# A change to a kernel

A Trainium2 kernel in raw Bass. Each change is traced through the code before it is run; then its result is given, and at the end why.

## The kernel

This version passes the check below.

~~~python
import concourse.bass as bass
from concourse import mybir
from contextlib import ExitStack
def dlrm_tower(nc, dense_ctx, ids, tables, w_top1, b_top1, w_top2, b_top2, w_top3, out):
    fp32 = mybir.dt.float32
    f32r = mybir.dt.float32r
    fp16 = mybir.dt.float16
    i32 = mybir.dt.int32
    ALU = mybir.AluOpType
    ACT = mybir.ActivationFunctionType
    P = 128
    BATCH, NF = ids.shape
    D = tables[0].shape[1]
    ND = dense_ctx.shape[1]
    H1 = w_top1.shape[1]
    H2 = w_top2.shape[1]
    T = 4
    MACRO = T * P
    HALF = MACRO // 2
    NM = BATCH // MACRO
    NJ = NF - 1
    NPAIR = NF * NJ // 2
    KZ = NPAIR + ND + 1
    ZC = [(c, min(P, KZ - c)) for c in range(0, KZ, P)]
    ROW = 32
    S = P // ROW
    GT = P // S
    GB = 4
    NQ = GT // GB
    ONEHOT = [10, 15, 20, 11, 21, 18, 26]
    IDS_RUNS = [(0, 3), (3, 5), (5, 7)]
    NO = len(ONEHOT)
    KT = 8
    RP = tables[ONEHOT[0]].shape[0] // KT
    BATCHES = [[0, 1, 2, 3], [5, 6, 7, 8], [12, 13, 16, 17], [22, 23, 24, 25], [4, 9, 14, 19]]
    SLOT = {f: n for n, f in enumerate(f for b in BATCHES for f in b)}
    NG = len(SLOT)
    NB = len(BATCHES)
    NS = 2
    ZB = [list(range(j, min(j + 4, NJ))) for j in range(0, NJ, 4)]
    NZ = len(ZB) + len(ZC)
    H1C = H1 // P
    H2C = H2 // P
    NH = H1C + H2C + 1
    U = 2 * NO
    U0 = NO + NO // 2
    MLP = {0: [[("pairs", 0), ("pairs", 1)], [("pairs", 2)], [("hidden1", 0)]],
           1: [[("hidden1", n)] for n in range(1, H1C)],
           2: [[("hidden2", n)] for n in range(H2C)] + [[("score", 0)]]}
    TURN = [[("turn", n) for n in range(b, min(b + 2, len(ZB)))] for b in range(0, len(ZB), 2)]
    def stretch(units, others, rows):
        units, others, rows = list(units), list(others), list(rows)
        steps = []
        for kind in "OXOXRXRORRXRO":
            if kind == "O" and units:
                u = units.pop(0)
                steps += [("onehot", u), ("ids", u + 2)]
            if kind == "X" and others:
                steps += others.pop(0)
            if kind == "R" and rows:
                steps.append(rows.pop(0))
        return steps
    def macro_steps(mlp_before, after):
        steps = []
        for t in range(T):
            steps += [("dots", t, q) for q in range(NQ)]
            units = range(U0 + t * U // T, U0 + (t + 1) * U // T)
            last = 2 * U if after else U
            others = TURN if t == T - 1 else (MLP[t] if mlp_before else [])
            rows = [("rows", t + 1, b) for b in range(NB)] if t + 1 < T or after else []
            steps += [x for x in stretch([u for u in units if u < last], others, rows)
                      if x[0] != "ids" or x[1] < last]
        return steps
    class Phase:
        def __init__(self, steps, before=None):
            self.steps, self.before = steps, before
            self.use, self.full = {}, {}
            for step in steps:
                if step[0] in ("rows", "onehot"):
                    if step[0] == "rows":
                        self.full[step] = len(self.full)
                    self.use[step] = len(self.use)
        def first_use(self, m):
            return len(PRO.use) + len(FIRST.use) * m if self is not PRO else 0
        def bank(self, step):
            return (self.first_use(0) + self.use[step]) % 2
        def free(self, m, step):
            return self.first_use(m) + self.use[step] - 1
        def filled(self, m, step):
            first = len(PRO.full) + len(FIRST.full) * m if self is not PRO else 0
            return first + self.full[step] + 1
        def out(self, m, step):
            if step in self.use:
                return self.first_use(m) + self.use[step] + 1
            _, t, b = step
            earlier = ("rows", t + T, b)
            return self.first_use(m) - len(self.before.use) + self.before.use[earlier] + 1
        def for_dve(self):
            steps = [("columns", U)] if self is PRO else [("ids16", 0)]
            for step in self.steps:
                if step[0] == "onehot":
                    if self is not LAST or step[1] + 1 < U:
                        steps.append(("columns", step[1] + 1))
                elif step == ("dots", 1, NQ - 1):
                    steps += [step, ("ids16", 1)]
                elif step[0] != "ids" and step[0] != "rows":
                    steps.append(step)
            return [x for x in steps if x[0] != "ids16" or self is not LAST]
    pro = [("ids", U), ("ids", U + 1)]
    for n in range(U0):
        pro += [("onehot", U + n), ("ids", U + n + 2)]
        if U0 - n <= NB:
            pro.append(("rows", T, NB - U0 + n))
    PRO = Phase(pro)
    FIRST = Phase(macro_steps(False, True), PRO)
    BODY = Phase(macro_steps(True, True), FIRST)
    LAST = Phase(macro_steps(True, False), BODY)
    TAIL = [step for n in range(3) for chunk in MLP[n] for step in chunk]
    assert len(FIRST.use) == len(BODY.use) and len(FIRST.use) % 2 == 0 and len(FIRST.full) == len(BODY.full)
    ctx = ExitStack()
    with ctx:
        def sb(name, shape, dt):
            return ctx.enter_context(nc.sbuf_tensor(name, shape, dt))
        def sem(name):
            return ctx.enter_context(nc.semaphore(name))
        ids_sb = sb("ids_sb", [P, NM * T, NF], i32)
        ids_now = sb("ids_now", [P, NS, NF], i32)
        ids16 = sb("ids16", [P, T, NO], fp16)
        idsb = sb("idsb", [P, 2, HALF], fp16)
        rowid = sb("rowid", [P, KT], fp32)
        ident = sb("ident", [P, P], fp32)
        ident16 = sb("ident16", [P, P], fp16)
        emb = sb("emb", [P, NS, NG, D], fp32)
        emb_t = sb("emb_t", [D, T, P, ROW], fp32)
        tab_hi = sb("tab_hi", [P, NO, KT, D], f32r)
        tab_lo = sb("tab_lo", [P, NO, KT, D], f32r)
        onehot = sb("onehot", [P, KT, HALF], f32r)
        dots = sb("dots", [P, NJ * T * GT], fp32)
        dots_v = dots[:, :].rearrange("p (j g) -> p j g", j=NJ)
        z = sb("z", [P, S, KZ], fp32)
        z_t = sb("z_t", [P, len(ZC), MACRO], fp32)
        h1 = sb("h1", [P, H1C, MACRO], fp32)
        w1 = sb("w1", [P, len(ZC), H1], fp32)
        w2 = sb("w2", [P, H1C, H2], fp32)
        w3 = sb("w3", [P, H2C], fp32)
        b2 = sb("b2", [P, H2C], fp32)
        start = sb("start", [P, 1], fp32)
        h2 = z_t[:, 0:H2C, :]
        y = z_t[0:1, len(ZC) - 1, :]
        NRAW = 3
        raw = [dots[0:RP, n * KT * D:(n + 1) * KT * D] for n in range(NRAW)]
        turned = [ctx.enter_context(nc.psum_tensor(f"turned{n}", [P, 512], fp32)) for n in range(2)]
        dot_ps = [ctx.enter_context(nc.psum_tensor(f"dot_ps{n}", [P, 512], fp32)) for n in range(2)]
        z_ps = [ctx.enter_context(nc.psum_tensor(f"z_ps{n}", [P, 512], fp32)) for n in range(2)]
        ids_ps = ctx.enter_context(nc.psum_tensor("ids_ps", [P, HALF], fp32))
        h_ps0 = ctx.enter_context(nc.psum_tensor("h_ps", [P, 512], fp32))
        h_ps = [h_ps0, z_ps[1]]
        ids_in = sem("ids_in")
        weights_in = sem("weights_in")
        dense_in = sem("dense_in")
        raw_in = [sem(f"raw_in{n}") for n in range(NRAW)]
        hi_done = sem("hi_done")
        lo_done = sem("lo_done")
        ident_zero = sem("ident_zero")
        ident_done = sem("ident_done")
        ident16_done = sem("ident16_done")
        rowid_done = sem("rowid_done")
        pads_done = sem("pads_done")
        ones_done = sem("ones_done")
        ids16_done = sem("ids16_done")
        tile_open = [sem(f"tile_open{n}") for n in range(NS)]
        gathered = [[sem(f"gathered{n}_{b}") for b in range(NB)] for n in range(NS)]
        rows_full = sem("rows_full")
        ids_full = sem("ids_full")
        ids_out = sem("ids_out")
        turned_out = sem("turned_out")
        onehot_full = sem("onehot_full")
        onehot_used = sem("onehot_used")
        dot_full = sem("dot_full")
        dot_out = [sem("dot_out_dve"), sem("dot_out_act")]
        z_full = sem("z_full")
        z_out = sem("z_out")
        h_full = sem("h_full")
        h_out = sem("h_out")
        y_sent = sem("y_sent")
        block = ctx.enter_context(nc.Block())
        def wait(engine, semaphore, count):
            if not isinstance(count, int) or count > 0:
                engine.wait_ge(semaphore, count)
        def hidden_use(step):
            return {"hidden1": 0, "hidden2": H1C, "score": H1C + H2C}[step[0]] + step[1]
        def batch_view(ap, feats):
            step = feats[1] - feats[0]
            if feats[-1] - feats[0] == step * (len(feats) - 1):
                return ap[:, feats[0]:feats[-1] + 1:step, :]
            jump = feats[2] - feats[0]
            return ap[:, feats[0]:feats[0] + 2 * jump, :].rearrange("d (a b) p -> d a b p", a=2)[:, :, 0:2, :]
        def own_dots(t, q, s):
            rows = slice(ROW * s, ROW * (s + 1))
            g0 = t * GT + q * GB
            return (dots_v[rows, :, g0:g0 + GB].rearrange("p j g -> p g j"),
                    dot_ps[q % 2][rows, 0:GB * S * NJ].rearrange("p (g c) -> p g c", g=GB)[:, :, s * NJ:(s + 1) * NJ])
        @block.sync
        def _(sp):
            sp.dma_start(ids_sb[:, :, :].rearrange("p (m t) f -> p m (t f)", t=T),
                         ids.rearrange("(m p t) f -> p m (t f)", m=NM, t=T)).then_inc(ids_in, 16)
            for n, f in enumerate(ONEHOT):
                wait(sp, lo_done, n - NRAW + 1)
                for p0, p1 in ((0, RP // 16 * 16), (RP // 16 * 16, RP)):
                    sp.dma_start(raw[n % NRAW][p0:p1, :],
                                 tables[f].rearrange("(p k) d -> p (k d)", k=KT)[p0:p1, :]).then_inc(raw_in[n % NRAW], 16)
            dense_v = dense_ctx.rearrange("(m g s t) c -> m t g s c", m=NM, s=S, t=T)
            def dense(m):
                wait(sp, z_full, NZ * m)
                for t in range(T):
                    sp.dma_start(z[t * GT:(t + 1) * GT, :, NPAIR:NPAIR + ND], dense_v[m, t]).then_inc(dense_in, 16)
            dense(0)
            for m in range(NM):
                if m + 1 < NM:
                    dense(m + 1)
                sp.wait_ge(h_out, NH * (m + 1))
                sp.dma_start(out[m * MACRO:(m + 1) * MACRO, :].rearrange("n o -> o n"), y[:, :]).then_inc(y_sent, 16)
            sp.wait_ge(y_sent, 16 * (NM + 1))
        @block.gpsimd
        def _(pool):
            nc.gpsimd.iota(rowid[0:RP, :], [[1, KT]], base=0, channel_multiplier=KT,
                           allow_small_or_imprecise_dtypes=True).then_inc(rowid_done, 1)
            pool.wait_ge(ident_zero, 1)
            nc.gpsimd.affine_select(out=ident[:, :], in_=ident[:, :], compare_op=ALU.not_equal, fill=1.0, base=0,
                                    pattern=[[-1, P]], channel_multiplier=1).then_inc(ident_done, 1)
            with pool.Fori(1, NM * T // NS + 1) as opened:
                for slot in range(NS):
                    pool.wait_ge(ids_in, 16)
                    pool.wait_ge(tile_open[slot], opened)
                    for b, feats in enumerate(BATCHES):
                        for f in feats:
                            nc.gpsimd.indirect_dma_start(
                                out=emb[:, slot, SLOT[f], :], out_offset=None, in_=tables[f],
                                in_offset=bass.IndirectOffsetOnAxis(ap=ids_now[:, slot, f:f + 1], axis=0),
                            ).then_inc(gathered[slot][b], 16)
        @block.tensor
        def _(pe):
            def spread_ids(ph, m, step):
                u = step[1]
                half, n = u // NO % 2, u % NO
                if n == 0:
                    pe.wait_ge(ids16_done, 2 * m + u // NO + 1)
                wait(pe, ids_out, U * m + u)
                for t in range(2):
                    last = nc.tensor.matmul(ids_ps[:, t * P:(t + 1) * P],
                                            ids16[:, 2 * half + t, n:n + 1].to_broadcast([P, P]), ident16[:, :],
                                            start=True, stop=True)
                last.then_inc(ids_full, 1)
            def onehot_unit(ph, m, step):
                u = step[1]
                n = u % NO
                bank = turned[ph.bank(step)]
                if ph is PRO and u < U + NO:
                    pe.wait_ge(hi_done, n + 1)
                    pe.wait_ge(lo_done, n + 1)
                wait(pe, turned_out, ph.free(m, step))
                for k in range(KT):
                    pe.wait_ge(onehot_full, KT * (U * m + u) + k + 1)
                    nc.tensor.matmul(bank[:, 0:HALF], tab_hi[0:RP, n, k, :], onehot[0:RP, k, :],
                                     start=(k == 0), stop=False)
                    nc.tensor.matmul(bank[:, 0:HALF], tab_lo[0:RP, n, k, :], onehot[0:RP, k, :],
                                     start=False, stop=(k == KT - 1)).then_inc(onehot_used, 1)
            def turn_rows(ph, m, step):
                _, t, b = step
                feats = BATCHES[b]
                pe.wait_ge(gathered[t % NS][b], 16 * len(feats) * (T // NS * m + t // NS + 1))
                wait(pe, turned_out, ph.free(m, step))
                for q, f in enumerate(feats):
                    last = nc.tensor.transpose(turned[ph.bank(step)][:, q * P:(q + 1) * P],
                                               emb[:, t % NS, SLOT[f], :], ident[:, :])
                last.then_inc(rows_full, 1)
            def dots_bank(ph, m, step):
                _, t, q = step
                if q == 0:
                    pe.wait_ge(turned_out, ph.out(m, ("rows", t, NB - 1)))
                for n in range(2):
                    wait(pe, dot_out[n], T * NQ * m + NQ * t + q - 1)
                for g in range(GB):
                    at = (q * GB + g) * S
                    four = emb_t[:, t, at:at + S, :]
                    last = nc.tensor.matmul(
                        dot_ps[q % 2][:, g * S * NJ:(g + 1) * S * NJ].rearrange("p (s j) -> p s j", j=NJ),
                        four.rearrange("d s f -> d (s f)"), four[:, :, 1:NF], start=True, stop=True)
                last.then_inc(dot_full, 1)
            def turn_dots(m, step):
                kind, n = step
                use = n if kind == "turn" else len(ZB) + n
                bank = z_ps[use % 2]
                if step == ("turn", 0):
                    for half in range(2):
                        pe.wait_ge(dot_out[half], T * NQ * (m + 1))
                if step == ("pairs", 0):
                    pe.wait_ge(z_out, NZ * m + len(ZB))
                    pe.wait_ge(dense_in, 16 * T * (m + 1))
                wait(pe, z_out, NZ * m + use - 1)
                if kind == "turn":
                    for q, j in enumerate(ZB[n]):
                        last = nc.tensor.transpose(bank[:, q * P:(q + 1) * P], dots_v[:, j, :], ident[:, :])
                else:
                    c, w = ZC[n]
                    for s in range(S):
                        last = nc.tensor.transpose(bank[0:w, s * P:(s + 1) * P], z[:, s, c:c + w], ident[:, :])
                last.then_inc(z_full, 1)
            def mlp(m, step):
                kind, n = step
                bank = h_ps[hidden_use(step) % 2]
                if step == ("hidden1", 0):
                    pe.wait_ge(z_out, NZ * (m + 1))
                if kind != "hidden1" or n >= 2:
                    pe.wait_ge(h_out, NH * m + {"hidden1": n - 1, "hidden2": H1C, "score": H1C + H2C}[kind])
                if kind == "hidden1":
                    for c, (_, w) in enumerate(ZC):
                        last = nc.tensor.matmul(bank[:, :], w1[0:w, c, n * P:(n + 1) * P], z_t[0:w, c, :],
                                                start=(c == 0), stop=(c == len(ZC) - 1))
                elif kind == "hidden2":
                    for c in range(H1C):
                        last = nc.tensor.matmul(bank[:, :], w2[:, c, n * P:(n + 1) * P], h1[:, c, :],
                                                start=(c == 0), stop=(c == H1C - 1))
                else:
                    for c in range(H2C):
                        last = nc.tensor.matmul(bank[0:1, :], w3[:, c:c + 1], h2[:, c, :],
                                                start=(c == 0), stop=(c == H2C - 1))
                last.then_inc(h_full, 1)
            def run(ph, m):
                for step in ph.steps:
                    if step[0] == "ids":
                        spread_ids(ph, m, step)
                    elif step[0] == "onehot":
                        onehot_unit(ph, m, step)
                    elif step[0] == "rows":
                        turn_rows(ph, m, step)
                    elif step[0] == "dots":
                        dots_bank(ph, m, step)
                    elif step[0] == "turn":
                        turn_dots(m, step)
                    elif step[0] == "pairs":
                        turn_dots(m - 1, step)
                    else:
                        mlp(m - 1, step)
            pe.wait_ge(ident16_done, 1)
            pe.wait_ge(ident_done, 1)
            run(PRO, -1)
            pe.wait_ge(pads_done, 1)
            run(FIRST, 0)
            pe.wait_ge(weights_in, 16 * 7)
            pe.wait_ge(ones_done, 1)
            with pe.Fori(1, NM - 1) as m:
                run(BODY, m)
            run(LAST, NM - 1)
            for step in TAIL:
                if step[0] == "pairs":
                    turn_dots(NM - 1, step)
                else:
                    mlp(NM - 1, step)
        @block.scalar
        def _(act):
            for c, (c0, w) in enumerate(ZC):
                rows = min(w, NPAIR + ND - c0)
                act.dma_start(w1[0:rows, c, :], w_top1[c0:c0 + rows, :]).then_inc(weights_in, 16)
            act.dma_start(w1[ZC[-1][1] - 1:ZC[-1][1], len(ZC) - 1, :],
                          b_top1.rearrange("(o h) -> o h", o=1)).then_inc(weights_in, 16)
            act.dma_start(w2[:, :, :], w_top2.rearrange("(c p) h -> p c h", p=P)).then_inc(weights_in, 16)
            with nc.allow_non_contiguous_dma(reason="512 single words, once"):
                act.dma_start(w3[:, :], w_top3.rearrange("(c p) o -> p (c o)", p=P)).then_inc(weights_in, 16)
                act.dma_start(b2[:, :], b_top2.rearrange("(c p) -> p c", p=P)).then_inc(weights_in, 16)
            def table_high(n):
                act.wait_ge(raw_in[n % NRAW], 32 * (n // NRAW + 1))
                nc.scalar.copy(tab_hi[0:RP, n, :, :], raw[n % NRAW].rearrange("p (k d) -> p k d", k=KT)
                               ).then_inc(hi_done, 1)
            def copy_ids(ph, m, step):
                u = step[1]
                if ph is PRO and u < U + NO:
                    table_high(u - U)
                act.wait_ge(ids_full, U * m + u + 1)
                if ph is not PRO or u >= U + 2:
                    act.wait_ge(onehot_full, KT * (U * m + u - 1))
                nc.scalar.copy(idsb[:, u % 2, :], ids_ps[:, :]).then_inc(ids_out, 1)
            def onehot_out(ph, m, step):
                u = step[1]
                half, n = u // NO % 2, u % NO
                act.wait_ge(onehot_used, KT * (U * m + u + 1))
                nc.scalar.copy(emb_t[:, 2 * half:2 * half + 2, :, ONEHOT[n]],
                               turned[ph.bank(step)][:, 0:HALF].rearrange("d (t p) -> d t p", t=2)
                               ).then_inc(turned_out, 1)
            def rows_out(ph, m, step):
                _, t, b = step
                feats = BATCHES[b]
                act.wait_ge(rows_full, ph.filled(m, step))
                dst = batch_view(emb_t[:, t % T, :, :].rearrange("d p f -> d f p"), feats)
                src = turned[ph.bank(step)][:, 0:len(feats) * P]
                if len(dst.shape) == 4:
                    src = src.rearrange("d (a b p) -> d a b p", a=2, b=2)
                else:
                    src = src.rearrange("d (q p) -> d q p", p=P)
                nc.scalar.copy(dst, src).then_inc(turned_out, 1)
            def dots_out(m, step):
                _, t, q = step
                act.wait_ge(dot_full, T * NQ * m + NQ * t + q + 1)
                for s in (2, 3):
                    last = nc.scalar.copy(*own_dots(t, q, s))
                last.then_inc(dot_out[1], 1)
            def mlp_out(m, step):
                kind, n = step
                bank = h_ps[hidden_use(step) % 2]
                act.wait_ge(h_full, NH * m + hidden_use(step) + 1)
                if kind == "hidden1":
                    nc.scalar.activation(h1[:, n, :], bank[:, :], ACT.Relu).then_inc(h_out, 1)
                elif kind == "hidden2":
                    nc.scalar.activation(h2[:, n, :], bank[:, :], ACT.Relu, bias=b2[:, n:n + 1]).then_inc(h_out, 1)
                else:
                    nc.scalar.copy(y.rearrange("o (g s t) -> o s t g", s=S, t=T),
                                   bank[0:1, :].rearrange("o (s t g) -> o s t g", s=S, t=T)).then_inc(h_out, 1)
            def run(ph, m):
                for step in ph.steps:
                    if step[0] == "ids":
                        copy_ids(ph, m, step)
                    elif step[0] == "onehot":
                        onehot_out(ph, m, step)
                    elif step[0] == "rows":
                        rows_out(ph, m, step)
                    elif step[0] == "dots":
                        dots_out(m, step)
                    elif step[0] in ("hidden1", "hidden2", "score"):
                        mlp_out(m - 1, step)
            run(PRO, -1)
            act.wait_ge(weights_in, 16 * 7)
            run(FIRST, 0)
            with act.Fori(1, NM - 1) as m:
                run(BODY, m)
            run(LAST, NM - 1)
            for step in TAIL:
                if step[0] != "pairs":
                    mlp_out(NM - 1, step)
        @block.vector
        def _(dve):
            def ids_for_tile(m, t):
                if isinstance(m, int) and T * m + t >= NM * T:
                    return
                nc.vector.tensor_copy(ids_now[:, t % NS, :],
                                      ids_sb[:, bass.ds(m * T + t, 1), :].rearrange("p m f -> p (m f)")
                                      ).then_inc(tile_open[t % NS], 1)
            def ids_to_fp16(m, half):
                for n0, n1 in IDS_RUNS:
                    f0, f1 = ONEHOT[n0], ONEHOT[n1 - 1]
                    last = nc.vector.tensor_copy(ids16[:, 2 * half:2 * half + 2, n0:n1],
                                                 ids_sb[:, bass.ds((m + 1) * T + 2 * half, 2),
                                                        f0:f1 + 1:ONEHOT[n0 + 1] - f0])
                last.then_inc(ids16_done, 1)
            def columns(ph, m, u):
                if ph is PRO and u < U + NO:
                    table_low(u - U)
                dve.wait_ge(ids_out, U * m + u + 1)
                for k in range(KT):
                    wait(dve, onehot_used, KT * (U * m + u - 1) + k + 1)
                    nc.vector.tensor_scalar(onehot[0:RP, k, :], idsb[0:RP, u % 2, :], rowid[0:RP, k:k + 1],
                                            None, ALU.is_equal).then_inc(onehot_full, 1)
            def dots_out(m, step):
                _, t, q = step
                dve.wait_ge(dot_full, T * NQ * m + NQ * t + q + 1)
                for s in (0, 1):
                    last = nc.vector.tensor_copy(*own_dots(t, q, s))
                last.then_inc(dot_out[0], 1)
                if q == 0:
                    ids_for_tile(m, t + NS)
            def turned_dots_out(m, step):
                kind, n = step
                if kind == "turn":
                    dve.wait_ge(z_full, NZ * m + n + 1)
                    for q, j in enumerate(ZB[n]):
                        off = j * (j + 1) // 2
                        last = nc.vector.tensor_copy(
                            z[:, :, off:off + j + 1],
                            z_ps[n % 2][:, q * P:(q + 1) * P].rearrange("g (s i) -> g s i", s=S)[:, :, 0:j + 1])
                    last.then_inc(z_out, 1)
                    return
                use = len(ZB) + n
                w = ZC[n][1]
                if n == len(ZC) - 1:
                    dve.wait_ge(y_sent, 16 * (m + 1))
                dve.wait_ge(z_full, NZ * m + use + 1)
                nc.vector.tensor_copy(z_t[0:w, n, :], z_ps[use % 2][0:w, :]).then_inc(z_out, 1)
            def table_low(n):
                dve.wait_ge(hi_done, n + 1)
                nc.vector.tensor_tensor(tab_lo[0:RP, n, :, :].rearrange("p k d -> p (k d)"), raw[n % NRAW],
                                        tab_hi[0:RP, n, :, :].rearrange("p k d -> p (k d)").bitcast(fp32),
                                        ALU.subtract).then_inc(lo_done, 1)
            def run(ph, m):
                for step in ph.for_dve():
                    if step[0] == "columns":
                        columns(ph, m, step[1])
                    elif step[0] == "ids16":
                        ids_to_fp16(m, step[1])
                    elif step[0] == "dots":
                        dots_out(m, step)
                    elif step[0] == "turn":
                        turned_dots_out(m, step)
                    elif step[0] == "pairs":
                        turned_dots_out(m - 1, step)
            nc.vector.memset(ident[:, :], 0.0).then_inc(ident_zero, 1)
            nc.vector.memset(start[:, :], 0.0).then_inc(y_sent, 16)
            dve.wait_ge(ids_in, 16)
            for t in range(NS):
                ids_for_tile(0, t)
            ids_to_fp16(-1, 0)
            ids_to_fp16(-1, 1)
            dve.wait_ge(ident_done, 1)
            nc.vector.tensor_copy(ident16[:, :], ident[:, :]).then_inc(ident16_done, 1)
            nc.vector.memset(z[:, :, KZ - 1:KZ], 1.0).then_inc(ones_done, 1)
            nc.vector.memset(emb_t[:, :, :, NF:ROW], 0.0).then_inc(pads_done, 1)
            dve.wait_ge(rowid_done, 1)
            run(PRO, -1)
            dve.wait_ge(lo_done, NO)
            run(FIRST, 0)
            with dve.Fori(1, NM - 1) as m:
                run(BODY, m)
            run(LAST, NM - 1)
            for step in TAIL:
                if step[0] == "pairs":
                    turned_dots_out(NM - 1, step)
_INS = ["dense_ctx", "ids"] + [f"tbl_{i}" for i in range(27)] + ["W_top1", "b_top1", "W_top2", "b_top2", "W_top3"]
def kernel(**inputs):
    import numpy as _np
    import concourse.bacc as _bacc
    from concourse import mybir as _mybir
    from concourse.bass_utils import run_bass_kernel_spmd as _run
    nc = _bacc.Bacc("TRN2", target_bir_lowering=False, num_devices=1)
    arrays, args = {}, {}
    for name in _INS:
        a = _np.ascontiguousarray(inputs[name])
        arrays[f"in_{name}_dram"] = a
        args[name] = nc.dram_tensor(f"in_{name}_dram", a.shape, _mybir.dt.from_np(a.dtype), kind="ExternalInput").ap()
    batch = inputs["ids"].shape[0]
    out = nc.dram_tensor("out_0_dram", (batch, 1), _mybir.dt.float32, kind="ExternalOutput").ap()
    dlrm_tower(nc, args["dense_ctx"], args["ids"], [args[f"tbl_{i}"] for i in range(27)],
               args["W_top1"], args["b_top1"], args["W_top2"], args["b_top2"], args["W_top3"], out)
    r = _run(nc, [arrays], core_ids=[0])
    return r.results[0]["out_0_dram"]
~~~

## The check

Each version is built for the chip and then run in the instruction-level simulator with its race detector on. The run must end, and the outputs must be finite and agree with the reference within bounds. A version can fail by a data race, a semaphore race, a deadlock, NaN or inf, wrong values, a read of memory that it has not written, or a refusal by the build. The simulator fills memory that was never written with NaN and refuses most reads of bytes that still belong to an earlier tile.

## Change 1, to the kernel above

~~~diff
--- before.py
+++ after.py
@@ -38,27 +38,33 @@
     NB = len(BATCHES)
     NS = 2
     ZB = [list(range(j, min(j + 4, NJ))) for j in range(0, NJ, 4)]
-    NZ = len(ZB) + len(ZC)
+    NZ = len(ZB) + 2 * len(ZC)
     H1C = H1 // P
     H2C = H2 // P
-    NH = H1C + H2C + 1
+    NH = H2C + 1
     U = 2 * NO
     U0 = NO + NO // 2
-    MLP = {0: [[("pairs", 0), ("pairs", 1)], [("pairs", 2)], [("hidden1", 0)]],
-           1: [[("hidden1", n)] for n in range(1, H1C)],
-           2: [[("hidden2", n)] for n in range(H2C)] + [[("score", 0)]]}
+    def mlp_steps(h):
+        return ([[("pairs", h, 0), ("pairs", h, 1)], [("pairs", h, 2)]]
+                + [[("hidden1", h, n), ("hidden1", h, n + 1)] for n in range(0, H1C, 2)]
+                + [[("hidden2", h, n) for n in range(H2C)], [("score", h)]])
+    both = mlp_steps(0) + mlp_steps(1)
+    MLP = [both[0:4], both[4:8], both[8:12]]
     TURN = [[("turn", n) for n in range(b, min(b + 2, len(ZB)))] for b in range(0, len(ZB), 2)]
     def stretch(units, others, rows):
         units, others, rows = list(units), list(others), list(rows)
         steps = []
-        for kind in "OXOXRXRORRXRO":
-            if kind == "O" and units:
+        for kind in "OXOXRXRORRX":
+            if kind == "O" and len(units) > 1:
                 u = units.pop(0)
                 steps += [("onehot", u), ("ids", u + 2)]
             if kind == "X" and others:
                 steps += others.pop(0)
             if kind == "R" and rows:
                 steps.append(rows.pop(0))
+        steps += rows
+        for u in units:
+            steps += [("onehot", u), ("ids", u + 2)]
         return steps
     def macro_steps(mlp_before, after):
         steps = []
@@ -115,7 +121,7 @@
     FIRST = Phase(macro_steps(False, True), PRO)
     BODY = Phase(macro_steps(True, True), FIRST)
     LAST = Phase(macro_steps(True, False), BODY)
-    TAIL = [step for n in range(3) for chunk in MLP[n] for step in chunk]
+    TAIL = [step for chunk in both for step in chunk]
     assert len(FIRST.use) == len(BODY.use) and len(FIRST.use) % 2 == 0 and len(FIRST.full) == len(BODY.full)
     ctx = ExitStack()
     with ctx:
@@ -138,15 +144,24 @@
         dots = sb("dots", [P, NJ * T * GT], fp32)
         dots_v = dots[:, :].rearrange("p (j g) -> p j g", j=NJ)
         z = sb("z", [P, S, KZ], fp32)
-        z_t = sb("z_t", [P, len(ZC), MACRO], fp32)
-        h1 = sb("h1", [P, H1C, MACRO], fp32)
-        w1 = sb("w1", [P, len(ZC), H1], fp32)
-        w2 = sb("w2", [P, H1C, H2], fp32)
+        z_hi = sb("z_hi", [P, len(ZC), HALF], f32r)
+        z_lo = sb("z_lo", [P, len(ZC), HALF], f32r)
+        h1_hi = sb("h1_hi", [P, H1C, HALF], f32r)
+        h1_lo = sb("h1_lo", [P, H1C, HALF], f32r)
+        w1_hi = sb("w1_hi", [P, len(ZC), H1], f32r)
+        w1_lo = sb("w1_lo", [P, len(ZC), H1], f32r)
+        w2_hi = sb("w2_hi", [P, H1C, H2], f32r)
+        w2_lo = sb("w2_lo", [P, H1C, H2], f32r)
+        h2 = sb("h2", [P, H2C, HALF], fp32)
+        y = sb("y", [1, HALF], fp32)
         w3 = sb("w3", [P, H2C], fp32)
         b2 = sb("b2", [P, H2C], fp32)
-        start = sb("start", [P, 1], fp32)
-        h2 = z_t[:, 0:H2C, :]
-        y = z_t[0:1, len(ZC) - 1, :]
+        start = sb("start", [P, 2], fp32)
+        z_flat = z[:, :, :].rearrange("p s k -> p (s k)")
+        W_PARTS = [(P, z_flat[:, 0:2 * H1], w1_hi[:, 0:2, :], w1_lo[:, 0:2, :]),
+                   (ZC[2][1], z_flat[:, 0:H1], w1_hi[:, 2, :], w1_lo[:, 2, :]),
+                   (P, z_flat[:, 0:H1C * H2], w2_hi[:, :, :], w2_lo[:, :, :])]
+        W_COUNT = [16, 48, 64]
         NRAW = 3
         raw = [dots[0:RP, n * KT * D:(n + 1) * KT * D] for n in range(NRAW)]
         turned = [ctx.enter_context(nc.psum_tensor(f"turned{n}", [P, 512], fp32)) for n in range(2)]
@@ -158,6 +173,9 @@
         ids_in = sem("ids_in")
         weights_in = sem("weights_in")
         dense_in = sem("dense_in")
+        w_raw_in = sem("w_raw_in")
+        w_hi_done = sem("w_hi_done")
+        w_lo_done = sem("w_lo_done")
         raw_in = [sem(f"raw_in{n}") for n in range(NRAW)]
         hi_done = sem("hi_done")
         lo_done = sem("lo_done")
@@ -180,7 +198,10 @@
         dot_out = [sem("dot_out_dve"), sem("dot_out_act")]
         z_full = sem("z_full")
         z_out = sem("z_out")
+        z_hi_out = sem("z_hi_out")
         h_full = sem("h_full")
+        h1_hi_out = sem("h1_hi_out")
+        h1_out = sem("h1_out")
         h_out = sem("h_out")
         y_sent = sem("y_sent")
         block = ctx.enter_context(nc.Block())
@@ -188,7 +209,10 @@
             if not isinstance(count, int) or count > 0:
                 engine.wait_ge(semaphore, count)
         def hidden_use(step):
-            return {"hidden1": 0, "hidden2": H1C, "score": H1C + H2C}[step[0]] + step[1]
+            return {"hidden1": 0, "hidden2": H1C, "score": H1C + H2C}[step[0]] + (step[2] if len(step) > 2 else 0)
+        def pairs_use(step):
+            return len(ZB) + len(ZC) * step[1] + step[2]
+        NU = H1C + H2C + 1
         def batch_view(ap, feats):
             step = feats[1] - feats[0]
             if feats[-1] - feats[0] == step * (len(feats) - 1):
@@ -209,6 +233,16 @@
                 for p0, p1 in ((0, RP // 16 * 16), (RP // 16 * 16, RP)):
                     sp.dma_start(raw[n % NRAW][p0:p1, :],
                                  tables[f].rearrange("(p k) d -> p (k d)", k=KT)[p0:p1, :]).then_inc(raw_in[n % NRAW], 16)
+            full, rest = 2 * P, NPAIR + ND - 2 * P
+            sp.dma_start(z_flat[:, 0:2 * H1].rearrange("p (c h) -> p c h", c=2),
+                         w_top1[0:full, :].rearrange("(c p) h -> p c h", p=P)).then_inc(w_raw_in, 16)
+            sp.wait_ge(w_lo_done, 1)
+            sp.dma_start(z_flat[0:rest, 0:H1], w_top1[full:full + rest, :]).then_inc(w_raw_in, 16)
+            sp.dma_start(z_flat[rest:rest + 1, 0:H1], b_top1.rearrange("(o h) -> o h", o=1)).then_inc(w_raw_in, 16)
+            sp.wait_ge(w_lo_done, 2)
+            sp.dma_start(z_flat[:, 0:H1C * H2].rearrange("p (c h) -> p c h", c=H1C),
+                         w_top2.rearrange("(c p) h -> p c h", p=P)).then_inc(w_raw_in, 16)
+            sp.wait_ge(w_lo_done, 3)
             dense_v = dense_ctx.rearrange("(m g s t) c -> m t g s c", m=NM, s=S, t=T)
             def dense(m):
                 wait(sp, z_full, NZ * m)
@@ -218,9 +252,11 @@
             for m in range(NM):
                 if m + 1 < NM:
                     dense(m + 1)
-                sp.wait_ge(h_out, NH * (m + 1))
-                sp.dma_start(out[m * MACRO:(m + 1) * MACRO, :].rearrange("n o -> o n"), y[:, :]).then_inc(y_sent, 16)
-            sp.wait_ge(y_sent, 16 * (NM + 1))
+                for h in range(2):
+                    sp.wait_ge(h_out, 1 + NH * (2 * m + h + 1))
+                    sp.dma_start(out.rearrange("(m g h r) o -> m h o g r", m=NM, g=GT, h=2)[m, h],
+                                 y[:, :].rearrange("o (g r) -> o g r", g=GT)).then_inc(y_sent, 16)
+            sp.wait_ge(y_sent, 16 * (2 * NM + 1))
         @block.gpsimd
         def _(pool):
             nc.gpsimd.iota(rowid[0:RP, :], [[1, KT]], base=0, channel_multiplier=KT,
@@ -288,42 +324,55 @@
                         four.rearrange("d s f -> d (s f)"), four[:, :, 1:NF], start=True, stop=True)
                 last.then_inc(dot_full, 1)
             def turn_dots(m, step):
-                kind, n = step
-                use = n if kind == "turn" else len(ZB) + n
+                kind = step[0]
+                use = step[1] if kind == "turn" else pairs_use(step)
                 bank = z_ps[use % 2]
                 if step == ("turn", 0):
                     for half in range(2):
                         pe.wait_ge(dot_out[half], T * NQ * (m + 1))
-                if step == ("pairs", 0):
+                if step == ("pairs", 0, 0):
                     pe.wait_ge(z_out, NZ * m + len(ZB))
                     pe.wait_ge(dense_in, 16 * T * (m + 1))
-                wait(pe, z_out, NZ * m + use - 1)
+                wait(pe, z_out, NZ * m + max(use - 1, 0))
                 if kind == "turn":
-                    for q, j in enumerate(ZB[n]):
+                    for q, j in enumerate(ZB[step[1]]):
                         last = nc.tensor.transpose(bank[:, q * P:(q + 1) * P], dots_v[:, j, :], ident[:, :])
                 else:
+                    _, h, n = step
                     c, w = ZC[n]
-                    for s in range(S):
-                        last = nc.tensor.transpose(bank[0:w, s * P:(s + 1) * P], z[:, s, c:c + w], ident[:, :])
+                    for s in range(2):
+                        last = nc.tensor.transpose(bank[0:w, s * P:(s + 1) * P], z[:, 2 * h + s, c:c + w], ident[:, :])
                 last.then_inc(z_full, 1)
+            def product(bank, w_hi, w_lo, x_hi, x_lo, first, final):
+                nc.tensor.matmul(bank, w_hi, x_hi, start=first, stop=False)
+                nc.tensor.matmul(bank, w_hi, x_lo, start=False, stop=False)
+                return nc.tensor.matmul(bank, w_lo, x_hi, start=False, stop=final)
             def mlp(m, step):
-                kind, n = step
+                kind, h = step[0:2]
                 bank = h_ps[hidden_use(step) % 2]
-                if step == ("hidden1", 0):
-                    pe.wait_ge(z_out, NZ * (m + 1))
-                if kind != "hidden1" or n >= 2:
-                    pe.wait_ge(h_out, NH * m + {"hidden1": n - 1, "hidden2": H1C, "score": H1C + H2C}[kind])
+                half = 2 * m + h
                 if kind == "hidden1":
+                    n = step[2]
+                    if n == 0:
+                        pe.wait_ge(z_out, NZ * m + len(ZB) + len(ZC) * (h + 1))
+                        pe.wait_ge(h_out, 1 + NH * half)
+                    if n >= 2:
+                        pe.wait_ge(h1_out, H1C * half + n - 1)
+                    cols = slice(n * P, (n + 1) * P)
                     for c, (_, w) in enumerate(ZC):
-                        last = nc.tensor.matmul(bank[:, :], w1[0:w, c, n * P:(n + 1) * P], z_t[0:w, c, :],
-                                                start=(c == 0), stop=(c == len(ZC) - 1))
+                        last = product(bank[:, 0:HALF], w1_hi[0:w, c, cols], w1_lo[0:w, c, cols],
+                                       z_hi[0:w, c, :], z_lo[0:w, c, :], c == 0, c == len(ZC) - 1)
                 elif kind == "hidden2":
+                    n = step[2]
+                    pe.wait_ge(h1_out, H1C * (half + 1))
+                    cols = slice(n * P, (n + 1) * P)
                     for c in range(H1C):
-                        last = nc.tensor.matmul(bank[:, :], w2[:, c, n * P:(n + 1) * P], h1[:, c, :],
-                                                start=(c == 0), stop=(c == H1C - 1))
+                        last = product(bank[:, 0:HALF], w2_hi[:, c, cols], w2_lo[:, c, cols],
+                                       h1_hi[:, c, :], h1_lo[:, c, :], c == 0, c == H1C - 1)
                 else:
+                    pe.wait_ge(h_out, 1 + NH * half + H2C)
                     for c in range(H2C):
-                        last = nc.tensor.matmul(bank[0:1, :], w3[:, c:c + 1], h2[:, c, :],
+                        last = nc.tensor.matmul(bank[0:1, 0:HALF], w3[:, c:c + 1], h2[:, c, :],
                                                 start=(c == 0), stop=(c == H2C - 1))
                 last.then_inc(h_full, 1)
             def run(ph, m):
@@ -347,7 +396,9 @@
             run(PRO, -1)
             pe.wait_ge(pads_done, 1)
             run(FIRST, 0)
-            pe.wait_ge(weights_in, 16 * 7)
+            pe.wait_ge(weights_in, 16 * 2)
+            pe.wait_ge(w_hi_done, 3)
+            pe.wait_ge(w_lo_done, 3)
             pe.wait_ge(ones_done, 1)
             with pe.Fori(1, NM - 1) as m:
                 run(BODY, m)
@@ -359,12 +410,6 @@
                     mlp(NM - 1, step)
         @block.scalar
         def _(act):
-            for c, (c0, w) in enumerate(ZC):
-                rows = min(w, NPAIR + ND - c0)
-                act.dma_start(w1[0:rows, c, :], w_top1[c0:c0 + rows, :]).then_inc(weights_in, 16)
-            act.dma_start(w1[ZC[-1][1] - 1:ZC[-1][1], len(ZC) - 1, :],
-                          b_top1.rearrange("(o h) -> o h", o=1)).then_inc(weights_in, 16)
-            act.dma_start(w2[:, :, :], w_top2.rearrange("(c p) h -> p c h", p=P)).then_inc(weights_in, 16)
             with nc.allow_non_contiguous_dma(reason="512 single words, once"):
                 act.dma_start(w3[:, :], w_top3.rearrange("(c p) o -> p (c o)", p=P)).then_inc(weights_in, 16)
                 act.dma_start(b2[:, :], b_top2.rearrange("(c p) -> p c", p=P)).then_inc(weights_in, 16)
@@ -404,17 +449,32 @@
                 for s in (2, 3):
                     last = nc.scalar.copy(*own_dots(t, q, s))
                 last.then_inc(dot_out[1], 1)
+            def pairs_high(m, step):
+                _, h, n = step
+                w = ZC[n][1]
+                act.wait_ge(z_full, NZ * m + pairs_use(step) + 1)
+                nc.scalar.copy(z_hi[0:w, n, :], z_ps[pairs_use(step) % 2][0:w, 0:HALF]).then_inc(z_hi_out, 1)
             def mlp_out(m, step):
-                kind, n = step
+                kind, h = step[0:2]
                 bank = h_ps[hidden_use(step) % 2]
-                act.wait_ge(h_full, NH * m + hidden_use(step) + 1)
+                act.wait_ge(h_full, NU * (2 * m + h) + hidden_use(step) + 1)
                 if kind == "hidden1":
-                    nc.scalar.activation(h1[:, n, :], bank[:, :], ACT.Relu).then_inc(h_out, 1)
+                    nc.scalar.activation(h1_hi[:, step[2], :], bank[:, 0:HALF], ACT.Relu).then_inc(h1_hi_out, 1)
                 elif kind == "hidden2":
-                    nc.scalar.activation(h2[:, n, :], bank[:, :], ACT.Relu, bias=b2[:, n:n + 1]).then_inc(h_out, 1)
+                    n = step[2]
+                    nc.scalar.activation(h2[:, n, :], bank[:, 0:HALF], ACT.Relu, bias=b2[:, n:n + 1]).then_inc(h_out, 1)
                 else:
-                    nc.scalar.copy(y.rearrange("o (g s t) -> o s t g", s=S, t=T),
-                                   bank[0:1, :].rearrange("o (s t g) -> o s t g", s=S, t=T)).then_inc(h_out, 1)
+                    act.wait_ge(y_sent, 16 * (2 * m + h + 1))
+                    nc.scalar.copy(y[:, :].rearrange("o (g s t) -> o s t g", s=2, t=T),
+                                   bank[0:1, 0:HALF].rearrange("o (s t g) -> o s t g", s=2, t=T)).then_inc(h_out, 1)
+            def weights_high(n):
+                rows, src, hi, _ = W_PARTS[n]
+                act.wait_ge(w_raw_in, W_COUNT[n])
+                dst = hi[0:rows]
+                src = src[0:rows, :]
+                if len(dst.shape) == 3:
+                    src = src.rearrange("p (c h) -> p c h", c=dst.shape[1])
+                nc.scalar.copy(dst, src).then_inc(w_hi_done, 1)
             def run(ph, m):
                 for step in ph.steps:
                     if step[0] == "ids":
@@ -425,16 +485,22 @@
                         rows_out(ph, m, step)
                     elif step[0] == "dots":
                         dots_out(m, step)
+                        if ph is FIRST and step[2] == NQ - 1 and step[1] < len(W_PARTS):
+                            weights_high(step[1])
+                    elif step[0] == "pairs":
+                        pairs_high(m - 1, step)
                     elif step[0] in ("hidden1", "hidden2", "score"):
                         mlp_out(m - 1, step)
             run(PRO, -1)
-            act.wait_ge(weights_in, 16 * 7)
+            act.wait_ge(weights_in, 16 * 2)
             run(FIRST, 0)
             with act.Fori(1, NM - 1) as m:
                 run(BODY, m)
             run(LAST, NM - 1)
             for step in TAIL:
-                if step[0] != "pairs":
+                if step[0] == "pairs":
+                    pairs_high(NM - 1, step)
+                else:
                     mlp_out(NM - 1, step)
         @block.vector
         def _(dve):
@@ -468,8 +534,8 @@
                 if q == 0:
                     ids_for_tile(m, t + NS)
             def turned_dots_out(m, step):
-                kind, n = step
-                if kind == "turn":
+                if step[0] == "turn":
+                    n = step[1]
                     dve.wait_ge(z_full, NZ * m + n + 1)
                     for q, j in enumerate(ZB[n]):
                         off = j * (j + 1) // 2
@@ -478,12 +544,26 @@
                             z_ps[n % 2][:, q * P:(q + 1) * P].rearrange("g (s i) -> g s i", s=S)[:, :, 0:j + 1])
                     last.then_inc(z_out, 1)
                     return
-                use = len(ZB) + n
+                _, h, n = step
                 w = ZC[n][1]
-                if n == len(ZC) - 1:
-                    dve.wait_ge(y_sent, 16 * (m + 1))
-                dve.wait_ge(z_full, NZ * m + use + 1)
-                nc.vector.tensor_copy(z_t[0:w, n, :], z_ps[use % 2][0:w, :]).then_inc(z_out, 1)
+                dve.wait_ge(z_hi_out, len(ZC) * (2 * m + h) + n + 1)
+                nc.vector.tensor_tensor(z_lo[0:w, n, :], z_ps[pairs_use(step) % 2][0:w, 0:HALF],
+                                        z_hi[0:w, n, :].bitcast(fp32), ALU.subtract).then_inc(z_out, 1)
+            def hidden1_low(m, step):
+                _, h, n = step
+                dve.wait_ge(h1_hi_out, H1C * (2 * m + h) + n + 1)
+                nc.vector.scalar_tensor_tensor(out=h1_lo[:, n, :], in0=h_ps[hidden_use(step) % 2][:, 0:HALF],
+                                               scalar=0.0, in1=h1_hi[:, n, :].bitcast(fp32),
+                                               op0=ALU.max, op1=ALU.subtract).then_inc(h1_out, 1)
+            def weights_low(n):
+                rows, src, hi, lo = W_PARTS[n]
+                dve.wait_ge(w_hi_done, n + 1)
+                flat = (lambda ap: ap[0:rows].rearrange("p c h -> p (c h)")) if n != 1 else (lambda ap: ap[0:rows])
+                nc.vector.tensor_tensor(flat(lo), src[0:rows, :], flat(hi).bitcast(fp32), ALU.subtract
+                                        ).then_inc(w_lo_done, 1)
+                if n == len(W_PARTS) - 1:
+                    dve.wait_ge(w_lo_done, n + 1)
+                    nc.vector.memset(z[:, :, KZ - 1:KZ], 1.0).then_inc(ones_done, 1)
             def table_low(n):
                 dve.wait_ge(hi_done, n + 1)
                 nc.vector.tensor_tensor(tab_lo[0:RP, n, :, :].rearrange("p k d -> p (k d)"), raw[n % NRAW],
@@ -497,12 +577,17 @@
                         ids_to_fp16(m, step[1])
                     elif step[0] == "dots":
                         dots_out(m, step)
+                        if ph is FIRST and step[2] == NQ - 1 and step[1] < len(W_PARTS):
+                            weights_low(step[1])
                     elif step[0] == "turn":
                         turned_dots_out(m, step)
                     elif step[0] == "pairs":
                         turned_dots_out(m - 1, step)
+                    elif step[0] == "hidden1":
+                        hidden1_low(m - 1, step)
             nc.vector.memset(ident[:, :], 0.0).then_inc(ident_zero, 1)
-            nc.vector.memset(start[:, :], 0.0).then_inc(y_sent, 16)
+            nc.vector.memset(start[:, 0:1], 0.0).then_inc(y_sent, 16)
+            nc.vector.memset(start[:, 1:2], 0.0).then_inc(h_out, 1)
             dve.wait_ge(ids_in, 16)
             for t in range(NS):
                 ids_for_tile(0, t)
@@ -510,7 +595,6 @@
             ids_to_fp16(-1, 1)
             dve.wait_ge(ident_done, 1)
             nc.vector.tensor_copy(ident16[:, :], ident[:, :]).then_inc(ident16_done, 1)
-            nc.vector.memset(z[:, :, KZ - 1:KZ], 1.0).then_inc(ones_done, 1)
             nc.vector.memset(emb_t[:, :, :, NF:ROW], 0.0).then_inc(pads_done, 1)
             dve.wait_ge(rowid_done, 1)
             run(PRO, -1)
@@ -522,6 +606,8 @@
             for step in TAIL:
                 if step[0] == "pairs":
                     turned_dots_out(NM - 1, step)
+                elif step[0] == "hidden1":
+                    hidden1_low(NM - 1, step)
 _INS = ["dense_ctx", "ids"] + [f"tbl_{i}" for i in range(27)] + ["W_top1", "b_top1", "W_top2", "b_top2", "W_top3"]
 def kernel(**inputs):
     import numpy as _np
~~~

### Trace

1. The diff, in order.
 - `NZ` becomes `len(ZB) + 2 * len(ZC)` and `NH` becomes `H2C + 1`. `MLP` is built from two half-macros, `both`.
 - `stretch` takes "OXOXRXRORRX", pops an O only if `len(units) > 1`, then appends leftover rows and leftover units.
 - `TAIL` follows `both`.
 - SBUF: `z_t`, `h1`, `w1`, `w2` go; hi/lo f32r pairs and separate `h2` and `y` come. `W_PARTS` stages weights in `z_flat`.
 - New semaphores: `w_raw_in`, `w_hi_done`, `w_lo_done`, `z_hi_out`, `h1_hi_out`, `h1_out`.
 - SP stages weights and sends two half outputs per macro.
 - PE `turn_dots`, `product` and `mlp` work per half, on `z_ps`/`h_ps`.
 - ACT gains `pairs_high` and `weights_high`; DVE gains low parts and `hidden1_low`. `h_out` starts at 1, and the ones memset moves into `weights_low`.

2. Constants. `ONEHOT` and `BATCHES` name features 0 to 26, so NF=27, NJ=26, `len(ZB)`=7, NPAIR=351 and `len(ZC)`=3. "512 single words" gives H2=256 and H2C=2. Twelve chunks in `both` give H1C=4. So NZ=13, NH=3, NU=7, NO=7, U=14, U0=10, NQ=8.

3. PSUM banks: does `h_ps[1]`, which is `z_ps[1]`, collide with pairs? Half 0 pairs are uses 7, 8, 9 on banks 1, 0, 1. hidden1 n=0 waits `z_out` ≥ 13m+10, and DVE increments that only after `z_hi_out`, so both readers have finished. n=2 and n=3 wait `h1_out`; hidden2 waits all four. The score waits `1 + NH * half + H2C`, so `z_ps[1]` is empty before half 1's use 11. Its next n=0 waits `1 + NH * half`, which covers the score copy. This holds.

4. Are `z_hi` and `h1_hi` overwritten while matmuls read them? Half 1's `pairs_high` waits a `z_full` raised by a transpose that PE issues after half 0's score. The Trainium skill's TensorE page states that matmuls start and complete in program order, so the earlier reads are done. The same holds for `h1_hi`/`h1_lo` through `h_full`, and for `h2`.

5. `y` and its counters. ACT's score copy for half k waits `y_sent` ≥ 16(k+1): the memset's 16 plus k sends. SP waits `h_out` ≥ 1+3(k+1). Could SP stall in `dense(m+1)`? It needs `z_full` 13(m+1), which half 1's pairs raise; ACT reaches them after score copy 2m, and that needs only sends issued in trip m-1. No cycle. The output view has r=8, matching s=2 by t=4, so the indices agree.

6. Weight staging. Each reuse of `z_flat` follows `w_lo_done`; ACT waits counts 16, 48 and 64, each being every DMA issued so far. Row `rest` gets `b_top1`, so all `ZC[2][1]` rows are written. `dense(0)` waits `w_lo_done` 3, and the ones memset follows the same count. PE waits all three parts before BODY. This holds. `scalar_tensor_tensor` has one PSUM input, which VectorE allows.

7. Space. D must be 128, since `turned` spans 128 partitions. Per partition: small id and identity tiles 2,096; emb 20,480; emb_t 65,536; tables 57,344; onehot 8,192; dots 13,312; z at most 6,144; z hi/lo 6,144; h1 8,192; w1 12,288; w2 8,192; h2 2,048; y 1,024; w3, b2, start 24. That is 211,016 bytes plus 432·NM for `ids_sb`. The SBUF page gives about 208 KiB usable, 212,992, leaving room for NM=4. BATCH is not printed, so this stays open as a tight fit.

8. `stretch`, units per t: `U0 + t*U//T` gives 10–12, 13–16, 17–19 and 20–23. In FIRST and BODY, t=1 holds four units, so unit 13 is popped by the first O, before the rows. Does the order still put every one-hot copy before the dots that read it? Unit 13 has half 1 and n=6: it writes `emb_t[:, 2:4, :, 26]`. dots(2,0) waits the count of ("rows", 2, 4), which comes after unit 13. Units 14 to 20 finish by the start of t=3, before its rows. The body trips hold.

9. LAST: `last` = U = 14. For t=0 the units are [10, 11, 12]; for t=1 the filter leaves [13]. Every O now meets `len(units) > 1` false, so 13 is not popped. Four R's pop, `steps += rows` adds ("rows", 2, 4), and only then does `for u in units` append ("onehot", 13). The old string popped it at its first O, before any row.

10. Does a wait cover the new order? After unit 13's matmuls, PE goes to dots(2,0), whose wait is `pe.wait_ge(turned_out, ph.out(m, ("rows", t, NB - 1)))`. That count is `first_use + use + 1` for rows(2,4). Unit 13 is the next use, and its copy raises `turned_out` to one more, so the wait passes without it.
 - The `dot_out` waits ask for T·NQ·m + 16 + q - 1: q=0 needs the copies of dots(1,6) and q=1 those of dots(1,7), both before unit 13 on ACT.
 - Only q=2 needs ACT's copy of dots(2,0), which follows the one-hot copy.

11. What overlaps? `onehot_out` waits `onehot_used`, raised by unit 13's own last matmul, then copies into `emb_t[:, 2:4, :, 26]`. PE meanwhile reads `emb_t[:, 2, at:at+S, :]`, all 32 columns, in dots(2,0) and (2,1). The shared bytes are feature 26 of tile 2, rows 0 to 31. Nothing orders ACT's write before PE's read. The old bytes there are the previous macro's rows, so the read is stale but finite.

12. Weighing. The unordered pair in LAST exists on every schedule; wrong values could follow from it, but the race detector meets the access itself. The space sum is the only competing fault and depends on an unprinted BATCH. The forecast is a data race on `emb_t` in the last macro, between ACT's copy of one-hot unit 13 and the PE dots of tile 2.

Verdict before the run: it fails with a data race (chance of passing: 5 in 100).

### Result

The version failed with a data race.

~~~text
RaceCondition: Single-core race (core 0)
WRITE(emb_t) without proper synchronization with prior op READ(emb_t) which is PE instruction #2181, but this WRITE is only synchronized with PE instructions through #2180.
Prior Instruction I-3099 :  PE Matmult wait:S[dot_out_act]>=111 out=[dt.float32@dot_ps0_set:[[512, 128], [1, 104]]] in=[dt.float32@emb_t_set+8193:[[16384, 128], [32, 4], [1, 26]], dt.float32@emb_t_set+8192:[[16384, 128], [1, 128]]] start_tensor_calc=True stop_tensor_calc=True tile_size=(128, 128) tile_position=(0, 0) 
Current Instruction I-4372 : ACT TensorCopy wait:S[onehot_used]>=448 out=[dt.float32@emb_t_set+8218:[[16384, 128], [32, 256]]] in=[dt.float32@turned0_set:[[512, 128], [1, 256]]]  update:S[turned_out]++1
~~~

## Trying a fix

Steps 9 and 10 found this: the late write is unit 13's ACT copy, its `onehot_used` count 448 being 8·(14·3+13+1), and the earlier read is dots(2,0), waiting `dot_out_act` ≥ 111. `stretch` must not hold back a lone unit.

~~~diff
--- before.py
+++ after.py
@@ -54,7 +54,8 @@
     def stretch(units, others, rows):
         units, others, rows = list(units), list(others), list(rows)
+        held = int(len(units) > 1)
         steps = []
         for kind in "OXOXRXRORRX":
-            if kind == "O" and len(units) > 1:
+            if kind == "O" and len(units) > held:
                 u = units.pop(0)
                 steps += [("onehot", u), ("ids", u + 2)]
~~~

In LAST, unit 13 is again popped at the first O, before ("rows", 2, 4), so the `turned_out` wait of dots(2,0) counts its copy. Lists of three or four units keep their order, so FIRST and BODY are unchanged. All engines read the same step list, so banks and counts agree. The unreached code, above all TAIL, could still hide a fault, but its waits repeat those of BODY with m = 3. Chance of passing: 88 in 100.

The patched version passed the check.

The pass confirms the order: unit 13 is popped by the first O of the t=1 stretch in `LAST`, so the count that dots(2,0) waits for covers its copy. It cures the fault with no added wait, and FIRST and BODY keep their held-back unit; only the lone unit in `LAST` gives up its place after the rows. On `turned_out`, `dots_bank` still waits by the rows alone, so another reorder could break it. The patched version was not run on a chip.

## Why change 1 failed

The rule is that PE's dots must be ordered after ACT's copy of every unit that they read. Of the waits of dots(2,0) itself only the `turned_out` wait can give that order, and it names the rows alone, so step order had to supply the rest.

In the passing kernel the first O of "OXOXRXRORRXRO" took unit 13 before any row. The Trainium skill's overview says engines run in parallel, ordered only by semaphores, so a chip could read the previous macro's feature 26; not run.

The trace in hindsight. Steps 9 to 11 decided it: order in `LAST`, the count one short, and the `emb_t` overlap for dots(2,0).

Step 8 is false in "Units 14 to 20 finish by the start of t=3": the ranges give 20–23 to t=3, so unit 20 runs after dots(3,*), as the first O of that stretch. It still precedes the rows, so the conclusion stands.

Step 7 left BATCH open. The message's wait gives m=3 in `LAST`, so NM=4 and the total is 211,016 + 1,728 = 212,744 bytes at most, under about 212,800, and the build went through. The patched version has the same buffers.

To carry over. When a step order is rearranged and a wait counts up to one named step of a shared counter, work out for each phase, the shortened last one included, whether every producer of the consumer's buffer still comes before that step or is ordered before the consumer by another wait.
